# A change to a kernel

A Trainium2 kernel in raw Bass. Each change is traced through the code before it is run; then its result is given, and at the end why.

## The inputs

From the reference program:

~~~python
kernel_name = 'mk_adj_preln_d2_adj_r2_2010b6'
_drawn_inputs = setup_inputs
def setup_inputs(seed: int=0):
    np.random.seed(seed)
    _w = jnp.asarray
    def _rec_inputs():
        import jax
        import jax.numpy as jnp
        _gk = jax.random.key(seed)
        x = -0.000929 + 1 * jax.random.normal(jax.random.fold_in(_gk, 1), (8192, 64), jnp.float32)
        _a = jax.random.bernoulli(jax.random.fold_in(_gk, 2), 0.000244141, (8192, 8192))
        _a = jnp.logical_or(_a, jnp.swapaxes(_a, -1, -2))
        _a = jnp.logical_or(_a, jnp.eye(8192, dtype=bool))
        _af = _a.astype(jnp.float32)
        _af = _af * jax.random.uniform(jax.random.fold_in(_gk, 3), (8192, 8192), jnp.float32, 0.05, 1)
        adj = _af
        return (x, adj)
    x, adj = _rec_inputs()
    def _L0_gnn_setup():
        import jax, jax.numpy as jnp
        import numpy as np
        P_DROP = 0.1
        key = jax.random.key(seed)
        k1, k2, k3 = jax.random.split(key, 3)
        N, D = (8192, 64)
        x = jax.random.normal(k1, (N, D), dtype=jnp.float32)
        adj = jax.random.uniform(k2, (N, N), dtype=jnp.float32)
        u = jax.random.uniform(k3, (N, D), dtype=jnp.float32)
        return {'x': x, 'adj': adj, 'u': u}
    _L0_gnn_all = _L0_gnn_setup()
    _L0_gnn_in = {k: v for k, v in _L0_gnn_all.items() if k in ('u',)}
    del _L0_gnn_all
    def _L1_gnn_setup():
        import jax, jax.numpy as jnp
        import numpy as np
        N = 8192
        F_IN = 64
        F_OUT = 64
        key = jax.random.key(seed)
        k1, k2, k3 = jax.random.split(key, 3)
        inp = jax.random.normal(k1, (N, F_IN), dtype=jnp.float32)
        adj = jax.random.uniform(k2, (N, N), dtype=jnp.float32)
        limit = np.sqrt(6.0 / (F_IN + F_OUT)).astype(np.float32)
        W = jax.random.uniform(k3, (F_IN, F_OUT), dtype=jnp.float32, minval=-limit, maxval=limit)
        b = jnp.zeros((F_OUT,), dtype=jnp.float32)
        return {'input': inp, 'adj': adj, 'W': W, 'b': b}
    _L1_gnn_all = _L1_gnn_setup()
    _L1_gnn_in = {k: v for k, v in _L1_gnn_all.items() if k in ('W', 'b')}
    del _L1_gnn_all
    return {'x': x, 'adj': adj, 'L0_gnn_u': _L0_gnn_in['u'], 'L1_gnn_W': _L1_gnn_in['W'], 'L1_gnn_b': _L1_gnn_in['b']}
def setup_inputs(seed=0):
    import zlib
    import numpy as np
    out = dict(_drawn_inputs(seed))
    spreads = {'L1_gnn_b': (0.0, 0.1)}
    factors = {}
    for name, (base, spread) in spreads.items():
        noise = np.random.default_rng([zlib.crc32(name.encode()), seed]).standard_normal(out[name].shape)
        drawn = base * np.exp(spread * noise) if base else spread * noise
        out[name] = jnp.asarray(drawn.astype(out[name].dtype))
    for name, factor in factors.items():
        out[name] = (out[name] * factor).astype(out[name].dtype)
    return out
~~~

## The kernel

This version passes the check below. Parts that the changes do not touch are left out, as marked.

~~~python
import concourse.bass as bass
from concourse import mybir
from contextlib import ExitStack
P = 128
N = 8192
D = 64
BLK = 512
BLOCKS = N // BLK
TILES = BLK // P
HALVES = 2
HALF_BLK = BLK // HALVES
HALF_TILES = TILES // HALVES
UNITS = BLOCKS + 1
PAIRS = BLOCKS // 2
KEPT = 2
SLOTS = 15
AHEAD_ROWS, AHEAD_TO = 2, BLOCKS
SEVEN_FROM = 4
SEVEN_LOAD, SEVEN_MADE, SEVEN_SETS = 2, 3, 2
SUM_BANKS, SEVEN_BANKS = 2, 4
STEP, BLOCK_LOAD, LANDING, MARGIN, H2_LEAD, ROW_LEAD, SEVEN_OFF = 0.858, 2.49, 1.6, 8.0, 8.0, 10.0, (3.0, 6.0)
PARTS = [(0, PAIRS // 2), (PAIRS // 2, PAIRS)]
PART_OF = [n for n, (p0, p1) in enumerate(PARTS) for _ in range(p0, p1)]
TERMS = [(1, 0, 0, 0, 1), (1, 1, 0, 0, 1), (2, 0, 0, 0, 1), (2, 1, 0, 0, 1),
         (1, 0, 1, 0, 1), (1, 1, 2, 1, 1), (2, 0, 2, 1, 1), (2, 1, 2, 1, 1),
         (1, 1, 3, 0, 1), (2, 0, 1, 1, 1), (2, 1, 3, 0, 1),
         (1, 1, 3, 1, 1), (2, 0, 2, 0, 1), (2, 1, 3, 1, 1),
         (1, 1, 0, 1, -1), (2, 1, 1, 1, 1)]
SQ = 32
DROP = 0.1
EPS = 1e-05
class Load:
    def __init__(self, kind, i, k):
        self.kind, self.i, self.k = kind, i, k
        self.size = 0.5 if kind == "top" and i == 0 else 1.0
        self.first = self.until = None
    def offset(self, i):
        return i % 2 * HALF_TILES * BLK if self.kind == "top" and self.i else 0
class Item:
    def __init__(self, kind, operands, k, row=None, unit=None, tiles=range(TILES)):
        self.kind, self.operands, self.k, self.row, self.unit, self.tiles = kind, operands, k, row, unit, tiles
        self.steps = 2 if kind == "one" else 3.5 if kind == "seven" else len(tiles)
        self.needs = k + 2 if tiles.stop == TILES or k else 1
        self.sum = None
    def loads(self):
        return [load for _, loads in self.operands for load in loads]
class Sum:
    def __init__(self, p, half, n):
        self.p, self.half, self.first, self.ahead, self.seven = p, half, n, None, None
def stays(i, k):
    return k <= i // 2 * 2 + 1 + KEPT
def merged(queues, windows):
    total = sum(t.steps * STEP for q in queues for t in q)
    done, now, out = [0] * len(queues), 0.0, []
    while any(d < len(q) for d, q in zip(done, queues)):
        best = None
        for n, q in enumerate(queues):
            if done[n] == len(q):
                continue
            begin, end = windows[n][0], max(total - windows[n][1], windows[n][0] + 1.0)
            if now < begin and any(d < len(r) and now >= w[0] for d, r, w in zip(done, queues, windows)):
                continue
            at = begin + (end - begin) * (done[n] + 0.5) / len(q)
            if best is None or at < best[0]:
                best = (at, n)
        t = queues[best[1]][done[best[1]]]
        done[best[1]] += 1
        out.append(t)
        now += t.steps * STEP
    return out
class Order:
    def __init__(self):
        self.whole = {}
        self.left = [[Load("left", half, pair) for pair in range(PAIRS)] for half in range(HALVES)]
        self.top = [[Load("top", p, half) for p in range(PAIRS)] for half in range(HALVES)]
        self.waiting = []
    def operand(self, i, k):
        if i == 0:
            return i, [self.left[half][k // 2] for half in range(HALVES)]
        return i, [self.whole.setdefault((i, k), Load("whole", i, k))]
    def one(self, s, k):
        return Item("one", [self.operand(s, k)], k, s, s + 1)
    def both(self, s, k):
        return Item("seven" if s >= SEVEN_FROM else "both", [self.operand(s, k)], k, s, s + 1)
    def layer_1_of(self, s):
        far = [j for j in range(s, BLOCKS) if not stays(s, j)]
        near = [j for j in range(s, BLOCKS) if stays(s, j)]
        return [self.one(s, j) for j in far + near[::-1]]
    def layer_1_of_half(self, half):
        near = [pair for pair in range(PAIRS) if stays(0, 2 * pair)]
        far = [pair for pair in range(PAIRS) if not stays(0, 2 * pair)]
        return [Item("one", [(0, [self.left[half][pair]])], 2 * pair, 0, half)
                for pair in (near + far if half == 0 else far + near[::-1])]
    def layer_2_of(self, k, ones):
        late = []
        if k % 2 == 0:
# ... lines 97 to 101 left out
        for p in range(PAIRS - 1, -1, -1):
            if 2 * p + 1 <= k:
                if stays(2 * p, k):
                    late.append(Item("pair", [self.operand(2 * p, k), self.operand(2 * p + 1, k)], k))
                else:
                    again = [(i, [Load("again", i, k)]) for i in (2 * p, 2 * p + 1)]
                    self.waiting.append((min(k + 2, BLOCKS), Item("pair", again, k)))
        return late
    def first_rows(self):
        items, kept, more, ready, here = [], [], [], [], set()
        array = transfer = 0.0
        self.taken = set()
        for unit in range(AHEAD_ROWS + HALVES):
# ... lines 115 to 161 left out
    def items(self):
        items, left = self.first_rows()
        for s in range(AHEAD_ROWS + 1, BLOCKS + 1):
            ones = self.layer_1_of(s)
            both = left + [self.both(s, j) for j in range(s - 1) if s < BLOCKS and (s, j) not in self.taken]
            left = []
            late = self.layer_2_of(s - 1, ones)
            again = [t for at, t in self.waiting if at <= s]
            if s == BLOCKS:
                items += [t for t in again if t.k < s - 1] + late + [t for t in again if t.k == s - 1]
            else:
                work = STEP * sum(t.steps for t in ones + both + late)
                loads = BLOCK_LOAD * (len(ones) + len(both) + 1)
                again = again[:max(0, int((0.97 * work - loads) / (2 * BLOCK_LOAD - 4 * STEP * 0.97)))]
                items += merged([both, ones, again, late], [SEVEN_OFF, (0, 0), (0, 0), (ROW_LEAD, 0)])
            self.waiting = [w for w in self.waiting if w[1] not in again]
        assert not self.waiting
        return items
def plan():
    items = Order().items()
# ... lines 182 to 196 left out
        load.before, load.arrived = holder[load.slot], 16 * count[load.slot]
# ... lines 198 to 203 left out
        t.nth, t.set = n, n % SEVEN_SETS
        t.at = max(t.n - SEVEN_MADE, t.loads()[0].released, sevens[n - SEVEN_SETS].n if n >= SEVEN_SETS else 0)
        assert t.at < t.n
    unit_items = {m: [[], []] for m in range(UNITS)}
    for n, t in enumerate(items):
        if t.unit is not None:
            for half in range(2):
                if t.kind == "one" or (t.kind == "both" and half != t.row % 2) or (t.kind == "mix" and half == 1):
                    unit_items[t.unit][half].append(n)
    unit_first = {m: {half: h[0] for half, h in enumerate(halves) if h} for m, halves in unit_items.items()}
    unit_last = {m: {half: h[-1] for half, h in enumerate(halves) if h} for m, halves in unit_items.items()}
    unit_end = {max(t.n for t in items if t.unit == m): m for m in range(UNITS)}
    sums, row_sum = [], {}
    for n, t in enumerate(items):
# ... lines 218 to 225 left out
            t.sum.ahead = t.row
            sums.append(t.sum)
        elif t.kind in ("both", "seven"):
            if t.row not in row_sum:
                row_sum[t.row] = Sum(t.row // 2, t.row % 2, n)
                row_sum[t.row].seven = t.row if t.kind == "seven" else None
                sums.append(row_sum[t.row])
            t.sum = row_sum[t.row]
        if t.sum is not None:
            t.sum.last = n
    done, ahead_done, opened, seven_done = 0, {}, set(), {}
    for q in sorted(sums, key=lambda q: q.last):
        q.earlier = done
        halves = {(q.p, half) for half in ((0, 1) if q.half is None else (q.half,))}
        assert not halves & opened or halves <= opened
        q.opens = not halves & opened
        opened |= halves
        done += len(TERMS) if q.seven is not None else 1 if q.ahead is None else 2
        q.done = done
# ... lines 245 to 256 left out
        q.bank = min(range(SUM_BANKS if q.last >= sevens[0].n else len(bank_free)), key=lambda b: bank_free[b])
        assert bank_free[q.bank] < q.first, "more open sums than banks"
        q.before = bank_of[q.bank]
# ... lines 260 to 265 left out
def bass_gnn(nc, x, adj, u, wb, out):
    f32 = mybir.dt.float32
    ALU, ACT, AX = mybir.AluOpType, mybir.ActivationFunctionType, mybir.AxisListType
# ... lines 269 to 273 left out
    END = len(items)
    assert sorted(ahead_done) == list(range(1, BLOCKS))
    last = items[-1]
    assert last.kind == "pair" and last.sum.first == last.sum.last == END - 1 and finals[-1] == last.sum.p
    def last_bank(part):
        return (last.sum.bank + part) % SUM_BANKS
    def nodes_of(part):
        return slice(part * BLK // 2, (part + 1) * BLK // 2)
    def row_of(m):
        return max(0, m - 1)
    def tile_of(k, j):
        return (k // 2 * TILES + j) * 2 + k % 2
    def unit_tiles(m):
        tiles = width(m) // P
        at = tile_of(row_of(m), m * HALF_TILES if m < HALVES else 0)
        return slice(at, at + 2 * tiles - 1, 2)
    def width(m):
        return HALF_BLK if m < HALVES else BLK
    with ExitStack() as ctx:
        def sb(name, shape, dt=f32):
            return ctx.enter_context(nc.sbuf_tensor(name, shape, dt))
        def sem(name):
            return ctx.enter_context(nc.semaphore(name))
        blocks = sb("blocks", [P, SLOTS, TILES * BLK])
        features = sb("features", [P, N // P, 2 * D])
        x1 = sb("x1", [P, PAIRS, BLK])
        acc = sb("acc", [P, PAIRS, BLK])
# ... lines 301 to 315 left out
        row_sums = ctx.enter_context(nc.psum_tensor("row_sums", [P, 2, BLK], f32))
        banks = ctx.enter_context(nc.psum_tensor("banks", [P, SUM_BANKS + SEVEN_BANKS, BLK], f32))
# ... lines 318 to 338 left out
        seven_made = sem("seven_made")
        seven_mixed = sem("seven_mixed")
# ... lines 341 to 343 left out
        sum_added = sem("sum_added")
# ... lines 345 to 349 left out
        rows_ready = sem("rows_ready")
        stored = sem("stored")
        block = ctx.enter_context(nc.Block())
        def final_banks(n):
            at = SUM_BANKS + n % 2 * 2
            return banks[:, at:at + 2, :]
        def quarter(t, nodes, tiles):
            tile_rows = blocks[:, t.loads()[0].slot, :].rearrange("p (t n) -> p t n", n=BLK)
            return tile_rows[:, tiles * 2:tiles * 2 + 2, nodes * HALF_BLK:(nodes + 1) * HALF_BLK]
        def features_of(t, tiles, layer):
            at = tile_of(t.k, 2 * tiles)
            return features[:, at:at + 3:2, (layer - 1) * D:layer * D]
        def x1_half(s):
            return slice((1 - s % 2) * D, (2 - s % 2) * D)
        def x1_of(m):
            s, half = row_of(m), m % HALVES if m < HALVES else 0
            return x1[x1_half(s), s // 2, half * HALF_BLK:half * HALF_BLK + width(m)]
        def x_centred_of(p):
            return centred[p % len(centred)]
        def pair_tiles(p):
            return slice(2 * p * TILES, (2 * p + 2) * TILES)
        @block.sync
        def _(sp):
            for n, (p0, p1) in enumerate(PARTS):
                t = slice(2 * p0 * TILES, 2 * p1 * TILES)
                sp.dma_start(x1[:, p0:p1, :], x[:, p0:p1, :]).then_inc(x_arrived[n], 16)
                sp.dma_start(u_sb[:, t, :], u[:, t, :]).then_inc(u_arrived[n], 16)
            for load in loads:
                if load.before is not None:
                    sp.wait_ge(used, load.before.until + 1)
                slot, i, k = load.slot, load.i, load.k
                if load.kind == "left":
                    to, of = blocks[:, slot, :], adj[i * PAIRS + k, :, :]
                elif load.kind == "top" and i == 0:
                    at = HALF_TILES * BLK
                    to, of = blocks[:, slot, 0:at], adj[BLOCKS, :, k * at:(k + 1) * at]
                elif load.kind == "top":
                    to, of = blocks[:, slot, :], adj[(2 * i + k) * BLOCKS, :, :]
                elif i == 0:
                    to = blocks[:, slot, :].rearrange("p (h c) -> p h c", h=HALVES)
                    of = adj[0:BLOCKS].rearrange("(h a) p (b c) -> a b p h c", h=HALVES, b=2)[k // 2, k % 2]
                else:
                    to, of = blocks[:, slot, :], adj[i * BLOCKS + k, :, :]
                sp.dma_start(to, of).then_inc(block_arrived[slot], 16)
            for n, p in enumerate(finals[:-1]):
                sp.wait_ge(rows_ready, 2 * n + 2)
                sp.wait_ge(finished_taken, n + 1)
                sp.dma_start(out[:, p, :], x1[:, p, :]).then_inc(stored, 16)
            for part in range(2):
                sp.wait_ge(finished_taken, PAIRS + part)
                sp.dma_start(out[:, last.sum.p, nodes_of(part)], x1[:, last.sum.p, nodes_of(part)])\
                    .then_inc(stored, 16)
            sp.wait_ge(stored, 16 * (PAIRS + 1))
        @block.gpsimd
        def _(pool):
            nc.gpsimd.memset(eps[:, 0:1], EPS).then_inc(cleared, 1)
            nc.gpsimd.memset(eps[:, 1:2], (1.0 - DROP) ** 2 * EPS).then_inc(cleared, 1)
            pool.dma_start(w_twice[0:D, :], wb).then_inc(weights_arrived, 16)
            pool.dma_start(w_twice[D:P, :], wb).then_inc(weights_arrived, 16)
            nc.gpsimd.memset(centring[:, :], 0.0).then_inc(centring_made, 1)
            pool.wait_ge(centring_made, 1)
            for n in range(2):
                half = centring[(1 - n) * D:(2 - n) * D, n * D:(n + 1) * D]
                nc.gpsimd.memset(half, -1.0 / D).then_inc(centring_made, 1)
            for n in range(2):
                pool.wait_ge(centring_made, 3 + n)
                nc.gpsimd.affine_select(out=centring[:, :], in_=centring[:, :], compare_op=ALU.not_equal,
                                        fill=1.0 - 1.0 / D, base=(2 * n - 1) * D, pattern=[[-1, 2 * D]],
                                        channel_multiplier=1).then_inc(centring_made, 1)
            for t in sevens:
                b11, b12, b21, b22 = (features_of(t, tiles, layer) for tiles in range(2) for layer in (1, 2))
                t1, t2, t3, t4 = (mixed[:, t.set, n, :, :] for n in range(4))
                pool.wait_ge(h2_ready, t.needs)
                if t.nth >= SEVEN_SETS:
                    pool.wait_ge(used, sevens[t.nth - SEVEN_SETS].n + 1)
                nc.gpsimd.tensor_tensor(t1, b12, b11, ALU.subtract).then_inc(seven_mixed, 1)
                nc.gpsimd.tensor_tensor(t3, b22, b12, ALU.subtract).then_inc(seven_mixed, 1)
                pool.wait_ge(seven_mixed, 4 * t.nth + 1)
                nc.gpsimd.tensor_tensor(t2, b22, t1, ALU.subtract).then_inc(seven_mixed, 1)
                pool.wait_ge(seven_mixed, 4 * t.nth + 3)
                nc.gpsimd.tensor_tensor(t4, t2, b21, ALU.subtract).then_inc(seven_mixed, 1)
        @block.scalar
        def _(act):
            def squares_x(p):
                act.wait_ge(x_centred, p + 1)
                nc.scalar.activation(features[:, pair_tiles(p), D:2 * D], x_centred_of(p), ACT.Square)\
                    .then_inc(x_squared, 1)
            def deviation_x(p):
                t = pair_tiles(p)
                act.wait_ge(x_summed, p + 1)
                nc.scalar.activation(dev[:, t], square[:, t], ACT.Sqrt, bias=eps[:, 1:2],
                                     scale=(1.0 - DROP) ** 2 / D).then_inc(x_dev, 1)
            act.wait_ge(cleared, 2)
            nc.scalar.activation(dev[:, 0:1], eps[:, 0:1], ACT.Sqrt).then_inc(warm, 1)
            act.wait_ge(warm, 1)
            for p in range(PAIRS):
                squares_x(p)
                deviation_x(p)
            for m in range(UNITS):
                s = row_of(m)
                tiles = width(m) // P
                base = x1_half(s).start + SQ
                part = row_sums[base:base + SQ, m % 2, 0:width(m)].rearrange("p (t a f) -> p t a f", t=tiles, f=SQ)
                act.wait_ge(row_turned, m + 1)
                if m:
                    act.wait_ge(h2_ready, m)
                for a in range(P // SQ):
                    nc.scalar.activation(turned[a * SQ:(a + 1) * SQ, 0:tiles, SQ:D], part[:, :, a, :], ACT.Copy)\
                        .then_inc(row_placed_act, 1)
                if m == 0:
                    act.wait_ge(weights_arrived, 32)
                nc.scalar.activation(x1_of(m), x1_of(m), ACT.Identity, bias=bias[x1_half(s), :]).then_inc(biased, 1)
                act.wait_ge(h2_summed, m + 1)
                nc.scalar.activation(dev2[:, 0:tiles], square2[:, 0:tiles], ACT.Sqrt, bias=eps[:, 0:1], scale=1.0 / D)\
                    .then_inc(h2_dev, 1)
        @block.vector
        def _(dve):
            def sum_squares_x(p):
                t = pair_tiles(p)
                dve.wait_ge(x_squared, p + 1)
                nc.vector.tensor_reduce(square[:, t], features[:, t, D:2 * D], AX.X, ALU.add).then_inc(x_summed, 1)
            def scale_x(p):
                t = pair_tiles(p)
                dve.wait_ge(x_dev, p + 1)
                nc.vector.reciprocal(square[:, t], dev[:, t]).then_inc(x_scale, 1)
                dve.wait_ge(x_scale, p + 1)
                dve.wait_ge(u_arrived[PART_OF[p]], 16)
                nc.vector.scalar_tensor_tensor(
                    out=u_sb[:, t, :], in0=u_sb[:, t, :], scalar=DROP,
                    in1=square[:, t].unsqueeze(2).to_broadcast([P, 2 * TILES, D]), op0=ALU.is_ge, op1=ALU.mult)\
                    .then_inc(keep_scaled, 1)
            def drop_x(p):
                dve.wait_ge(keep_scaled, p + 1)
                nc.vector.scalar_tensor_tensor(
                    out=features[:, pair_tiles(p), 0:D], in0=x_centred_of(p), scalar=0.0,
                    in1=u_sb[:, pair_tiles(p), :], op0=ALU.max, op1=ALU.mult).then_inc(xd_ready, 1)
            h2_steps, row_steps = [0], [0]
            def link2(instruction):
                h2_steps[0] += 1
                instruction.then_inc(h2_step, 1)
                dve.wait_ge(h2_step, h2_steps[0])
            def unit_of_layer_1(m):
# ... lines 492 to 511 left out
                for a in range(P // SQ):
                    nc.vector.tensor_copy(turned[a * SQ:(a + 1) * SQ, 0:tiles, 0:SQ], part[:, :, a, :])\
                        .then_inc(row_placed, 1)
                dve.wait_ge(row_placed, (m + 1) * (P // SQ))
                dve.wait_ge(row_placed_act, (m + 1) * (P // SQ))
                link2(nc.vector.tensor_reduce(mean, mine, AX.X, ALU.add))
                link2(nc.vector.scalar_tensor_tensor(out=centre, in0=mean.unsqueeze(2).to_broadcast(shape),
                                                     scalar=-1.0 / D, in1=mine, op0=ALU.mult, op1=ALU.add))
                link2(nc.vector.tensor_tensor(power, centre, centre, ALU.mult))
                nc.vector.tensor_reduce(var, power, AX.X, ALU.add).then_inc(h2_summed, 1)
                dve.wait_ge(h2_dev, m + 1)
                link2(nc.vector.reciprocal(var, std))
                nc.vector.scalar_tensor_tensor(
# ... lines 525 to 527 left out
            def make_quarters(t):
                a11, a12, a21, a22 = (quarter(t, nodes, tiles) for nodes in range(2) for tiles in range(2))
                s1, s2, s4 = (quarters[:, t.set, n, :, :] for n in range(3))
                dve.wait_ge(block_arrived[t.loads()[0].slot], t.loads()[0].arrived)
                if t.nth >= SEVEN_SETS:
                    dve.wait_ge(used, sevens[t.nth - SEVEN_SETS].n + 1)
                nc.vector.tensor_tensor(s1, a21, a22, ALU.add).then_inc(seven_made, 1)
                dve.wait_ge(seven_made, 4 * t.nth + 1)
                nc.vector.tensor_tensor(s2, s1, a11, ALU.subtract).then_inc(seven_made, 1)
                dve.wait_ge(seven_made, 4 * t.nth + 2)
                nc.vector.tensor_tensor(s4, a12, s2, ALU.subtract).then_inc(seven_made, 1)
                nc.vector.tensor_tensor(a21, a11, a21, ALU.subtract).then_inc(seven_made, 1)
            def add_seven(q):
                dve.wait_ge(used, q.last + 1)
                done = {}
                for n, (layer, nodes, bank, half, sign) in enumerate(TERMS):
                    dve.wait_ge(sum_added, q.earlier + done.get((layer, nodes), 0))
                    done[layer, nodes] = n + 1
                    at = q.half if layer == 2 else 1 - q.half
                    to = (acc if layer == 2 else x1)[at * D:(at + 1) * D, q.p, nodes_of(nodes)]
                    nc.vector.tensor_tensor(to, to, banks[half * D:(half + 1) * D, SUM_BANKS + bank, 0:HALF_BLK],
                                            ALU.add if sign > 0 else ALU.subtract).then_inc(sum_added, 1)
            def add_sum(q):
                at = slice(0, P) if q.half is None else slice(q.half * D, (q.half + 1) * D)
                dve.wait_ge(used, q.last + 1)
                if q.earlier:
                    dve.wait_ge(sum_added, q.earlier)
                else:
                    dve.wait_ge(xd_ready, PAIRS)
                mine = acc[at, q.p, :]
                if q.opens:
                    nc.vector.tensor_copy(mine, banks[at, q.bank, :]).then_inc(sum_added, 1)
                else:
                    nc.vector.tensor_tensor(mine, mine, banks[at, q.bank, :], ALU.add).then_inc(sum_added, 1)
                if q.ahead is not None:
                    at = slice((1 - q.half) * D, (2 - q.half) * D)
                    mine = x1[at, q.p, :]
                    nc.vector.tensor_tensor(mine, mine, banks[at, q.bank, :], ALU.add).then_inc(sum_added, 1)
            def pair_of_rows(p):
                n = final_of[p]
                bank, half = final_banks(n), BLK // 2
                dve.wait_ge(finished_ready, n + 1)
                if n == 0:
                    dve.wait_ge(biased, UNITS)
                left, right = x1[:, p, 0:half], x1[:, p, half:BLK]
                nc.vector.tensor_tensor(left, left, bank[:, 0, 0:half], ALU.add).then_inc(rows_ready, 1)
                nc.vector.tensor_tensor(right[0:D, :], right[0:D, :], bank[D:P, 1, 0:half], ALU.add)\
                    .then_inc(rows_ready, 1)
                nc.vector.tensor_tensor(right[D:P, :], right[D:P, :], bank[0:D, 1, 0:half], ALU.add)\
                    .then_inc(finished_taken, 1)
            for p in range(PAIRS + 1):
                if p < PAIRS:
# ... lines 580 to 583 left out
            def add_last(part):
                dve.wait_ge(last_summed, part + 1)
                dve.wait_ge(sum_added, last.sum.earlier + part)
                mine = acc[:, last.sum.p, nodes_of(part)]
                nc.vector.tensor_tensor(mine, mine, banks[:, last_bank(part), nodes_of(part)], ALU.add)\
                    .then_inc(sum_added, 1)
            def last_pair_of_rows(part):
                mine = x1[:, last.sum.p, nodes_of(part)]
                dve.wait_ge(finished_ready, PAIRS + part)
                nc.vector.tensor_tensor(mine, mine, final_banks(PAIRS - 1 + part)[:, 0, 0:BLK // 2], ALU.add)\
                    .then_inc(finished_taken, 1)
            for n in range(END - 1):
                if n in closing:
# ... lines 597 to 611 left out
        def _(pe):
            def arrived(t):
                for load in t.loads():
                    if load.first == t.n:
                        pe.wait_ge(block_arrived[load.slot], load.arrived)
            def pieces(operand, k, j):
                i, loads = operand
                if i:
                    at = loads[0].offset(i) + (j % HALF_TILES if loads[0].kind == "top" else j) * BLK
                    return [(slice(0, BLK), blocks[:, loads[0].slot, at:at + BLK])]
                found = []
                for half in range(HALVES):
                    at = ((half if loads[0].kind == "again" else k % 2) * TILES + j) * HALF_BLK
                    slot = loads[half if loads[0].kind == "left" else 0].slot
                    found.append((slice(half * HALF_BLK, (half + 1) * HALF_BLK), blocks[:, slot, at:at + HALF_BLK]))
                return found
            def layer_1(t, operand, k, j, half, first, last):
                at = slice(half * D, (half + 1) * D)
                (nodes, tile), = pieces(operand, k, j)
                return nc.tensor.matmul(row_sums[at, t.unit % 2, nodes], features[:, tile_of(k, j), 0:D], tile,
                                        start=first and t.n == unit_first[t.unit][half],
                                        stop=last and t.n == unit_last[t.unit][half])
            def layer_1_of_half_row(t):
                load = t.operands[0][1][0]
                for j in range(2 * TILES):
                    half, at = j % 2, j * HALF_BLK
                    done = nc.tensor.matmul(row_sums[half * D:(half + 1) * D, t.unit % 2, 0:HALF_BLK],
                                            features[:, tile_of(t.k + j // TILES, j % TILES), 0:D],
                                            blocks[:, load.slot, at:at + HALF_BLK],
                                            start=j < 2 and t.n == unit_first[t.unit][half],
                                            stop=j >= 2 * TILES - 2 and t.n == unit_last[t.unit][half])
                return done
            def layer_1_ahead(t, j, half):
                at = slice(half * D, (half + 1) * D)
                (nodes, tile), = pieces(t.operands[0], t.k, j)
                return nc.tensor.matmul(banks[at, t.sum.bank, nodes], features[:, tile_of(t.k, j), 0:D], tile,
                                        start=j == t.tiles[0], stop=j == t.tiles[-1])
            def layer_2(t, operand, j, half):
                at = slice(half * D, (half + 1) * D)
                (nodes, tile), = pieces(operand, t.k, j)
                return nc.tensor.matmul(banks[at, t.sum.bank, nodes], features[:, tile_of(t.k, j), D:2 * D], tile,
                                        start=t.n == t.sum.first and j == t.tiles[0],
                                        stop=t.n == t.sum.last and j == t.tiles[-1])
            def layer_2_of_row_0(t, n):
                for q in (2 * n, 2 * n + 1):
                    part, j = divmod(q, TILES)
                    nodes, tile = pieces(t.operands[0], t.k, j)[part]
                    nc.tensor.matmul(banks[0:D, t.sum.bank, nodes], features[:, tile_of(t.k, j), D:2 * D], tile,
                                     start=j == 0, stop=j == TILES - 1)
            def seven(t):
                a11, a12, s3, a22 = (quarter(t, nodes, tiles) for nodes in range(2) for tiles in range(2))
                s1, s2, s4 = (quarters[:, t.set, n, :, :] for n in range(3))
                b11, b12, b21, b22 = (features_of(t, tiles, layer) for tiles in range(2) for layer in (1, 2))
                t1, t2, t3, t4 = (mixed[:, t.set, n, :, :] for n in range(4))
                opens, closes = t.n == t.sum.first, t.n == t.sum.last
                def product(bank, half, of, by, j, only=False):
                    return nc.tensor.matmul(banks[half * D:(half + 1) * D, SUM_BANKS + bank, 0:HALF_BLK], by[:, j, :],
                                            of[:, j, :], start=opens and (only or j == 0),
                                            stop=closes and (only or j == 1))
                def products(bank, left, right):
                    for j in range(2):
                        product(bank, 0, *left, j)
                        product(bank, 1, *right, j)
                pe.wait_ge(seven_mixed, 4 * t.nth + 4)
                products(0, (a11, b11), (a22, t4))
                pe.wait_ge(seven_made, 4 * t.nth + 1)
                products(1, (a12, b21), (s1, t1))
                pe.wait_ge(seven_made, 4 * t.nth + 3)
                products(2, (s4, b22), (s2, t2))
                pe.wait_ge(seven_made, 4 * t.nth + 4)
                product(3, 0, s3, t3, 0, only=True)
                return product(3, 1, s3, t3, 1, only=True)
            def lower(t, j):
                if t.operands[0][0] == 0:
                    layer_2_of_row_0(t, j)
                else:
                    layer_2(t, t.operands[0], j, 0)
            def multiply(t):
                s, m = t.row, t.unit
                if m is not None and m >= 2 and t.n == min(unit_first[m].values()):
                    pe.wait_ge(row_placed, (m - 1) * (P // SQ))
                    pe.wait_ge(row_placed_act, (m - 1) * (P // SQ))
                if s == 0:
                    pe.wait_ge(xd_ready, t.k // 2 + 1)
                if t.sum is not None:
                    pe.wait_ge(h2_ready, t.needs)
                    if t.n == t.sum.first and t.sum.before is not None:
                        pe.wait_ge(sum_added, t.sum.before.done)
                arrived(t)
                if s == 0:
# ... lines 702 to 704 left out
                else:
                    for j in t.tiles:
                        if t.kind == "one":
                            done = layer_1(t, t.operands[0], t.k, j, j % 2, j < 2, j >= TILES - 2)
                        elif t.kind == "both":
                            layer_1(t, t.operands[0], t.k, j, 1 - s % 2, j == 0, j == TILES - 1)
                            done = layer_2(t, t.operands[0], j, s % 2)
                        elif t.kind == "ahead":
                            layer_1_ahead(t, j, 1 - s % 2)
# ... lines 714 to 716 left out
                            done = layer_2(t, t.operands[1], j, 1)
                        else:
                            lower(t, j)
                            done = layer_1(t, t.operands[1], t.k1, j, 1, j == 0, j == TILES - 1)
                done.then_inc(used, 1)
            def finish(n, r, c, bank, acc_of):
                return nc.tensor.matmul(final_banks(n)[c * D:(c + 1) * D, bank, 0:acc_of.shape[1]],
                                        w_twice[r * D:(r + 1) * D, 0:D], acc_of, start=True, stop=True)
            def finish_pair(p):
                n = final_of[p]
                if n == 0:
                    pe.wait_ge(weights_arrived, 32)
                    pe.wait_ge(sum_added, max(seven_done.values()))
                if n >= 2:
                    pe.wait_ge(rows_ready, 2 * (n - 1))
                    pe.wait_ge(finished_taken, n - 1)
                pe.wait_ge(sum_added, closing[pair_end[p]].done)
                for bank in range(2):
                    for r in range(2):
                        done = finish(n, r, 1 - r if bank == 0 else r, bank,
                                      acc[r * D:(r + 1) * D, p, bank * BLK // 2:(bank + 1) * BLK // 2])
                done.then_inc(finished_ready, 1)
            def multiply_last(part):
                if part == 0:
                    pe.wait_ge(h2_ready, last.needs)
                    pe.wait_ge(sum_added, last.sum.before.done)
                    arrived(last)
                else:
                    pe.wait_ge(sum_added, last.sum.earlier)
                for j in range(TILES):
                    for half in range(2):
                        for nodes, tile in pieces(last.operands[half], last.k, j):
                            if nodes.stop - nodes.start == BLK:
                                tile = tile[:, nodes_of(part)]
                            elif nodes != nodes_of(part):
                                continue
                            done = nc.tensor.matmul(banks[half * D:(half + 1) * D, last_bank(part), nodes_of(part)],
                                                    features[:, tile_of(last.k, j), D:2 * D], tile,
                                                    start=j == 0, stop=j == TILES - 1)
                done.then_inc(last_summed, 1)
            def finish_last(part):
                pe.wait_ge(rows_ready, 2 * (PAIRS - 2 + part))
                pe.wait_ge(finished_taken, PAIRS - 2 + part)
                pe.wait_ge(sum_added, last.sum.earlier + 1 + part)
                for r in range(2):
                    done = finish(PAIRS - 1 + part, r, 1 - r, 0, acc[r * D:(r + 1) * D, last.sum.p, nodes_of(part)])
                done.then_inc(finished_ready, 1)
# ... lines 764 to 782 left out
def kernel(x, adj, L0_gnn_u, L1_gnn_W, L1_gnn_b):
# ... lines 784 to 786 left out
    def by_partition(a):
        return np.ascontiguousarray(np.asarray(a).reshape(PAIRS, 2, TILES, P, D).transpose(3, 0, 2, 1, 4))
    blocks = np.asarray(adj).reshape(BLOCKS, BLK, BLOCKS, TILES, P).transpose(0, 2, 4, 3, 1)
    left = blocks[0].reshape(PAIRS, 2, P, TILES, HALVES, HALF_BLK).transpose(4, 0, 2, 1, 3, 5)
# ... lines 791 to 800 left out
    args = [nc.dram_tensor(f"in_{name}", a.shape, mybir.dt.from_np(a.dtype), kind="ExternalInput").ap()
            for name, a in arrays.items()]
    out = nc.dram_tensor("out", (P, PAIRS, BLK), mybir.dt.float32, kind="ExternalOutput").ap()
# ... lines 804 to 808 left out
~~~

## The check

Each version is built for the chip and then run in the instruction-level simulator with its race detector on. The run must end, and the outputs must be finite and agree with the reference within bounds. A version can fail by a data race, a semaphore race, a deadlock, NaN or inf, wrong values, a read of memory that it has not written, or a refusal by the build. The simulator fills memory that was never written with NaN and refuses most reads of bytes that still belong to an earlier tile.

## Change 1, to the kernel above

~~~diff
--- before.py
+++ after.py
@@ -17,15 +17,15 @@
 AHEAD_ROWS, AHEAD_TO = 2, BLOCKS
 SEVEN_FROM = 4
 SEVEN_LOAD, SEVEN_MADE, SEVEN_SETS = 2, 3, 2
-SUM_BANKS, SEVEN_BANKS = 2, 4
-STEP, BLOCK_LOAD, LANDING, MARGIN, H2_LEAD, ROW_LEAD, SEVEN_OFF = 0.858, 2.49, 1.6, 8.0, 8.0, 10.0, (3.0, 6.0)
+SUM_BANKS, SEVEN_BANKS = 4, 2
+STEP, BLOCK_LOAD, LANDING, MARGIN, H2_LEAD, SEVEN_OFF, LATE_OFF = 0.858, 2.49, 1.6, 8.0, 8.0, (12.0, 8.0), (14.0, 30.0)
 PARTS = [(0, PAIRS // 2), (PAIRS // 2, PAIRS)]
 PART_OF = [n for n, (p0, p1) in enumerate(PARTS) for _ in range(p0, p1)]
-TERMS = [(1, 0, 0, 0, 1), (1, 1, 0, 0, 1), (2, 0, 0, 0, 1), (2, 1, 0, 0, 1),
-         (1, 0, 1, 0, 1), (1, 1, 2, 1, 1), (2, 0, 2, 1, 1), (2, 1, 2, 1, 1),
-         (1, 1, 3, 0, 1), (2, 0, 1, 1, 1), (2, 1, 3, 0, 1),
-         (1, 1, 3, 1, 1), (2, 0, 2, 0, 1), (2, 1, 3, 1, 1),
-         (1, 1, 0, 1, -1), (2, 1, 1, 1, 1)]
+A11_B11, S2_T2, S1_T1, S4_B22, S3_T3 = (0, 0, 0), (0, 0, 1), (1, 0, 0), (0, 1, 0), (0, 1, 1)
+BOTH_NODES = 2
+TERMS = [(1, BOTH_NODES, A11_B11, True), (1, 1, S2_T2, True), (1, 1, S3_T3, True),
+         (2, BOTH_NODES, A11_B11, True), (2, BOTH_NODES, S1_T1, True), (2, BOTH_NODES, S2_T2, True),
+         (2, BOTH_NODES, S4_B22, False)]
 SQ = 32
 DROP = 0.1
 EPS = 1e-05
@@ -81,7 +81,8 @@
     def one(self, s, k):
         return Item("one", [self.operand(s, k)], k, s, s + 1)
     def both(self, s, k):
-        return Item("seven" if s >= SEVEN_FROM else "both", [self.operand(s, k)], k, s, s + 1)
+        whole = s < SEVEN_FROM or (s, k) == (BLOCKS - 1, BLOCKS - 2)
+        return Item("both" if whole else "seven", [self.operand(s, k)], k, s, s + 1)
     def layer_1_of(self, s):
         far = [j for j in range(s, BLOCKS) if not stays(s, j)]
         near = [j for j in range(s, BLOCKS) if stays(s, j)]
@@ -173,7 +174,7 @@
                 work = STEP * sum(t.steps for t in ones + both + late)
                 loads = BLOCK_LOAD * (len(ones) + len(both) + 1)
                 again = again[:max(0, int((0.97 * work - loads) / (2 * BLOCK_LOAD - 4 * STEP * 0.97)))]
-                items += merged([both, ones, again, late], [SEVEN_OFF, (0, 0), (0, 0), (ROW_LEAD, 0)])
+                items += merged([both, ones, again, late], [SEVEN_OFF, (0, 0), (0, 0), LATE_OFF])
             self.waiting = [w for w in self.waiting if w[1] not in again]
         assert not self.waiting
         return items
@@ -208,7 +209,8 @@
     for n, t in enumerate(items):
         if t.unit is not None:
             for half in range(2):
-                if t.kind == "one" or (t.kind == "both" and half != t.row % 2) or (t.kind == "mix" and half == 1):
+                if t.kind in ("one", "seven") or (t.kind == "both" and half != t.row % 2) \
+                        or (t.kind == "mix" and half == 1):
                     unit_items[t.unit][half].append(n)
     unit_first = {m: {half: h[0] for half, h in enumerate(halves) if h} for m, halves in unit_items.items()}
     unit_last = {m: {half: h[-1] for half, h in enumerate(halves) if h} for m, halves in unit_items.items()}
@@ -226,11 +228,11 @@
             t.sum.ahead = t.row
             sums.append(t.sum)
         elif t.kind in ("both", "seven"):
-            if t.row not in row_sum:
-                row_sum[t.row] = Sum(t.row // 2, t.row % 2, n)
-                row_sum[t.row].seven = t.row if t.kind == "seven" else None
-                sums.append(row_sum[t.row])
-            t.sum = row_sum[t.row]
+            if (t.row, t.kind) not in row_sum:
+                row_sum[t.row, t.kind] = Sum(t.row // 2, t.row % 2, n)
+                row_sum[t.row, t.kind].seven = t.row if t.kind == "seven" else None
+                sums.append(row_sum[t.row, t.kind])
+            t.sum = row_sum[t.row, t.kind]
         if t.sum is not None:
             t.sum.last = n
     done, ahead_done, opened, seven_done = 0, {}, set(), {}
@@ -351,8 +353,7 @@
         stored = sem("stored")
         block = ctx.enter_context(nc.Block())
         def final_banks(n):
-            at = SUM_BANKS + n % 2 * 2
-            return banks[:, at:at + 2, :]
+            return row_sums if n % 2 else banks[:, SUM_BANKS:SUM_BANKS + 2, :]
         def quarter(t, nodes, tiles):
             tile_rows = blocks[:, t.loads()[0].slot, :].rearrange("p (t n) -> p t n", n=BLK)
             return tile_rows[:, tiles * 2:tiles * 2 + 2, nodes * HALF_BLK:(nodes + 1) * HALF_BLK]
@@ -427,7 +428,7 @@
                 pool.wait_ge(seven_mixed, 4 * t.nth + 1)
                 nc.gpsimd.tensor_tensor(t2, b22, t1, ALU.subtract).then_inc(seven_mixed, 1)
                 pool.wait_ge(seven_mixed, 4 * t.nth + 3)
-                nc.gpsimd.tensor_tensor(t4, t2, b21, ALU.subtract).then_inc(seven_mixed, 1)
+                nc.gpsimd.tensor_tensor(t4, b21, t2, ALU.subtract).then_inc(seven_mixed, 1)
         @block.scalar
         def _(act):
             def squares_x(p):
@@ -532,21 +533,27 @@
                 if t.nth >= SEVEN_SETS:
                     dve.wait_ge(used, sevens[t.nth - SEVEN_SETS].n + 1)
                 nc.vector.tensor_tensor(s1, a21, a22, ALU.add).then_inc(seven_made, 1)
+                nc.vector.tensor_tensor(a21, a11, a21, ALU.subtract).then_inc(seven_made, 1)
                 dve.wait_ge(seven_made, 4 * t.nth + 1)
                 nc.vector.tensor_tensor(s2, s1, a11, ALU.subtract).then_inc(seven_made, 1)
-                dve.wait_ge(seven_made, 4 * t.nth + 2)
+                dve.wait_ge(seven_made, 4 * t.nth + 3)
                 nc.vector.tensor_tensor(s4, a12, s2, ALU.subtract).then_inc(seven_made, 1)
-                nc.vector.tensor_tensor(a21, a11, a21, ALU.subtract).then_inc(seven_made, 1)
             def add_seven(q):
                 dve.wait_ge(used, q.last + 1)
-                done = {}
-                for n, (layer, nodes, bank, half, sign) in enumerate(TERMS):
-                    dve.wait_ge(sum_added, q.earlier + done.get((layer, nodes), 0))
-                    done[layer, nodes] = n + 1
+                for n, (layer, nodes, (bank, half, column), shared) in enumerate(TERMS):
+                    if n == 0:
+                        dve.wait_ge(sum_added, q.earlier)
+                    elif TERMS[n - 1][0] == layer:
+                        dve.wait_ge(sum_added, q.earlier + n)
                     at = q.half if layer == 2 else 1 - q.half
-                    to = (acc if layer == 2 else x1)[at * D:(at + 1) * D, q.p, nodes_of(nodes)]
-                    nc.vector.tensor_tensor(to, to, banks[half * D:(half + 1) * D, SUM_BANKS + bank, 0:HALF_BLK],
-                                            ALU.add if sign > 0 else ALU.subtract).then_inc(sum_added, 1)
+                    to = (acc if layer == 2 else x1)[at * D:(at + 1) * D, q.p, :]
+                    found = banks[half * D:(half + 1) * D, SUM_BANKS + bank, :]
+                    if nodes != BOTH_NODES:
+                        to, found = to[:, nodes_of(nodes)], found[:, nodes_of(column)]
+                    elif shared:
+                        to = to.rearrange("p (h c) -> p h c", h=2)
+                        found = found[:, nodes_of(column)].unsqueeze(1).to_broadcast([D, 2, HALF_BLK])
+                    nc.vector.tensor_tensor(to, to, found, ALU.add).then_inc(sum_added, 1)
             def add_sum(q):
                 at = slice(0, P) if q.half is None else slice(q.half * D, (q.half + 1) * D)
                 dve.wait_ge(used, q.last + 1)
@@ -625,12 +632,14 @@
                     slot = loads[half if loads[0].kind == "left" else 0].slot
                     found.append((slice(half * HALF_BLK, (half + 1) * HALF_BLK), blocks[:, slot, at:at + HALF_BLK]))
                 return found
-            def layer_1(t, operand, k, j, half, first, last):
+            started = {(m, half): False for m in range(UNITS) for half in range(2)}
+            def layer_1(t, operand, k, j, half, last):
                 at = slice(half * D, (half + 1) * D)
                 (nodes, tile), = pieces(operand, k, j)
+                start, started[t.unit, half] = not started[t.unit, half], True
                 return nc.tensor.matmul(row_sums[at, t.unit % 2, nodes], features[:, tile_of(k, j), 0:D], tile,
-                                        start=first and t.n == unit_first[t.unit][half],
-                                        stop=last and t.n == unit_last[t.unit][half])
+                                        start=start, stop=last and t.n == unit_last[t.unit][half],
+                                        skip_group_check=t.row >= SEVEN_FROM)
             def layer_1_of_half_row(t):
                 load = t.operands[0][1][0]
                 for j in range(2 * TILES):
@@ -664,23 +673,31 @@
                 b11, b12, b21, b22 = (features_of(t, tiles, layer) for tiles in range(2) for layer in (1, 2))
                 t1, t2, t3, t4 = (mixed[:, t.set, n, :, :] for n in range(4))
                 opens, closes = t.n == t.sum.first, t.n == t.sum.last
-                def product(bank, half, of, by, j, only=False):
-                    return nc.tensor.matmul(banks[half * D:(half + 1) * D, SUM_BANKS + bank, 0:HALF_BLK], by[:, j, :],
-                                            of[:, j, :], start=opens and (only or j == 0),
-                                            stop=closes and (only or j == 1))
-                def products(bank, left, right):
-                    for j in range(2):
-                        product(bank, 0, *left, j)
-                        product(bank, 1, *right, j)
+                def product(to, of, by, j, first=False):
+                    bank, half, column = to
+                    return nc.tensor.matmul(banks[half * D:(half + 1) * D, SUM_BANKS + bank, nodes_of(column)],
+                                            by[:, j, :], of[:, j, :], start=opens and first and j == 0,
+                                            stop=closes and j == 1, skip_group_check=True)
+                def of_layer_1(half, nodes, of, by, j):
+                    nc.tensor.matmul(row_sums[half * D:(half + 1) * D, t.unit % 2, nodes_of(nodes)], by[:, j, :],
+                                     of[:, j, :], start=not started[t.unit, half], stop=t.n == unit_last[t.unit][half],
+                                     skip_group_check=True)
+                    started[t.unit, half] = True
                 pe.wait_ge(seven_mixed, 4 * t.nth + 4)
-                products(0, (a11, b11), (a22, t4))
-                pe.wait_ge(seven_made, 4 * t.nth + 1)
-                products(1, (a12, b21), (s1, t1))
-                pe.wait_ge(seven_made, 4 * t.nth + 3)
-                products(2, (s4, b22), (s2, t2))
+                for j in range(2):
+                    product(A11_B11, a11, b11, j, first=True)
+                    of_layer_1(1, 1, a22, t4, j)
+                for j in range(2):
+                    of_layer_1(j, 0, a12, b21, j)
+                pe.wait_ge(seven_made, 4 * t.nth + 2)
+                for j in range(2):
+                    product(S1_T1, s1, t1, j, first=True)
+                    product(S3_T3, s3, t3, j, first=True)
                 pe.wait_ge(seven_made, 4 * t.nth + 4)
-                product(3, 0, s3, t3, 0, only=True)
-                return product(3, 1, s3, t3, 1, only=True)
+                for j in range(2):
+                    product(S2_T2, s2, t2, j)
+                    done = product(S4_B22, s4, b22, j)
+                return done
             def lower(t, j):
                 if t.operands[0][0] == 0:
                     layer_2_of_row_0(t, j)
@@ -705,9 +722,9 @@
                 else:
                     for j in t.tiles:
                         if t.kind == "one":
-                            done = layer_1(t, t.operands[0], t.k, j, j % 2, j < 2, j >= TILES - 2)
+                            done = layer_1(t, t.operands[0], t.k, j, j % 2, j >= TILES - 2)
                         elif t.kind == "both":
-                            layer_1(t, t.operands[0], t.k, j, 1 - s % 2, j == 0, j == TILES - 1)
+                            layer_1(t, t.operands[0], t.k, j, 1 - s % 2, j == TILES - 1)
                             done = layer_2(t, t.operands[0], j, s % 2)
                         elif t.kind == "ahead":
                             layer_1_ahead(t, j, 1 - s % 2)
@@ -717,7 +734,7 @@
                             done = layer_2(t, t.operands[1], j, 1)
                         else:
                             lower(t, j)
-                            done = layer_1(t, t.operands[1], t.k1, j, 1, j == 0, j == TILES - 1)
+                            done = layer_1(t, t.operands[1], t.k1, j, 1, j == TILES - 1)
                 done.then_inc(used, 1)
             def finish(n, r, c, bank, acc_of):
                 return nc.tensor.matmul(final_banks(n)[c * D:(c + 1) * D, bank, 0:acc_of.shape[1]],
@@ -731,10 +748,10 @@
                     pe.wait_ge(rows_ready, 2 * (n - 1))
                     pe.wait_ge(finished_taken, n - 1)
                 pe.wait_ge(sum_added, closing[pair_end[p]].done)
-                for bank in range(2):
+                for part in range(2):
                     for r in range(2):
-                        done = finish(n, r, 1 - r if bank == 0 else r, bank,
-                                      acc[r * D:(r + 1) * D, p, bank * BLK // 2:(bank + 1) * BLK // 2])
+                        done = finish(n, r, 1 - r if part == 0 else r, part,
+                                      acc[r * D:(r + 1) * D, p, nodes_of(part)])
                 done.then_inc(finished_ready, 1)
             def multiply_last(part):
                 if part == 0:
~~~

### Trace

1. The hunks, in order.
- Constants: `SUM_BANKS, SEVEN_BANKS = 4, 2`; `ROW_LEAD` goes, `LATE_OFF` comes; `TERMS` shrinks from 16 to 7 entries.
- `both`: item (15, 14) becomes kind "both".
- `merged`: new windows.
- `unit_items`: sevens count in both halves of a unit.
- Sums: keyed by (row, kind).
- `final_banks`: odd n uses `row_sums`, even n uses banks 4 and 5.
- GpSimd: t4 changes sign.
- `make_quarters`: the write of a21 moves to second place. `add_seven` is rewritten.
- `layer_1`: start comes from `started`.
- `seven`: two products go to `row_sums`, five to banks 4 and 5.
- Callers and `finish_pair`: signatures and `nodes_of`.

2. Algebra. Is every product in the right output? With t1=b12-b11, t2=b22-t1, t3=b22-b12, s1=a21+a22, s2=s1-a11, s3=a11-a21 and s4=a12-s2, the outputs are:
- layer 1 nodes 0 = a11b11 + a12b21
- layer 1 nodes 1 = a11b11 + s2t2 + s3t3 + a22(b21-t2)
- layer 2 nodes 0 = a11b11 + s2t2 + s1t1 + s4b22
- layer 2 nodes 1 = a11b11 + s2t2 + s1t1 + s3t3

`TERMS` gives layer 1 a11b11 on both node halves, then s2t2 and s3t3 on nodes 1. `of_layer_1(1, 1, a22, t4, j)` and `of_layer_1(j, 0, a12, b21, j)` supply the rest. The new t4 is b21-t2, so its plus sign is right. Layer 2 takes three shared terms and then bank 0 half 1 whole, whose column 0 is s4b22 and column 1 is s3t3. All four agree.

3. Start bits in banks 4 and 5. The Trainium skill's PSUM page says that a first-flag matmul clears the bits of the whole 2 KiB bank on its quadrants, and that a later unflagged write overwrites where bits are clear. Does a late start destroy a neighbour?
- Bank 4 half 0: A11_B11 j=0 starts; S2_T2 follows without start, so j=0 overwrites and j=1 adds.
- Bank 4 half 1: S3_T3 starts before S4_B22 is issued, and S4_B22 has no start.
- Bank 5 half 0: S1_T1 starts alone.

In later items `opens` is false and everything adds. Halves are 64 partitions, so quadrants stay separate. Nothing is wiped.

4. Start bits in `row_sums`. For a unit whose first item is a seven, half 1 starts at a22t4 j=0 (columns 256..511) and half 0 at a12b21 j=0 (columns 0..255). The other columns are clear. The next matmul for half 1 in that seven is a22t4 j=1, which adds; then a12b21 j=1 writes columns 0..255 of half 1 and overwrites clear bits. A "one" later adds where set and overwrites where clear. Row s below 15 always has the "one" at j=s, four tiles with `j % 2`, so both halves get all 512 columns. In row 15 the "both" adds to half 0. Units 0 and 1 use `layer_1_of_half_row`, never `layer_1`, so `started` does not miss them.

5. Reuse of a `row_sums` bank. Unit 7 writes bank 1, last used by unit 5. The wait is `pe.wait_ge(row_placed, (m - 1) * (P // SQ))` = 24 with the same for ACT, at `min(unit_first[m].values())`. Since sevens now enter `unit_items`, the minimum covers the first seven, and 24 means that units 0..5 are placed. `unit_last` now takes in the sevens, so DVE waits for sevens too. Other reads in `unit_of_layer_1` are in lines left out. Could this wait hang? Items of unit m are in iteration m-1, after those of unit m-2, so the printed order has no cycle.

6. `seven_made`. For nth 0: s1 gives 1, s3 gives 2, s2 gives 3, s4 gives 4. PE waits 2 before s1 and s3, 4 before s2 and s4. DVE waits 1 before reading s1 and 3 before reading s2. For nth 5 the same with base 20. All increments come from one strict FIFO engine. The counts agree.

7. The moved `nc.vector.tensor_tensor(a21, a11, a21, ALU.subtract)` directly follows s1, which reads a21, with no wait. Is this a race? It is a write after a read on one engine, not a read of fresh data. The VectorE page says that the next op does not start until the pipe empties, and that this fails only as a visibility fence for read-after-write. Any early start would still trail s1's reads in the same address order; with two tensor inputs there is no split-port mode. The data is sound; a detector stricter than queue order remains a small risk. s2 and s4 do not read a21, and PE does not read it before the wait of 2.

8. `add_seven` chain. With q.earlier = E: n=0 waits E; n=1 waits E+1; n=2 waits E+2; n=3 changes to `acc` with no new wait, but E already orders the earlier `acc` writes; n=4, 5, 6 wait E+4, E+5, E+6. Seven increments match `len(TERMS)` in `done`. Shapes: `to` [64, 2, 256], `found` a [64, 256] slice broadcast to [64, 2, 256]. The unshared term is [64, 512]. There is one PSUM input per instruction and fp32 output to SBUF, which is legal.

9. GpSimd: t4 reads t2 after the wait of 4·nth+3 and reads b21 under `h2_ready`. Only operand order changed.

10. Two sums for row 15. The "seven" sum adds 7 and the "both" sum 1, each with its own `last`; `opened` holds (7, 1) after the first, so the second adds. `q.bank` for the "both" is in 0..3. The seven branch of the bank assignment and `seven_done` are partly left out, as is the hazard of early sums in banks 4 and 5. Four ordinary banks loosen the printed assertion.

11. Final banks. n=0 uses banks 4 and 5 after `max(seven_done.values())`. n=1 uses `row_sums`: is it free? A pair ends at k=15, whose item waited for `h2_ready` 17 = UNITS; placement waits on both engines precede the last h2. n=3 waits `rows_ready` 4 and `finished_taken` 2, so n=1 is consumed. n=7 (`row_sums`) waits 12 and 6, covering n=5; n=8 (banks 4, 5) waits 14 and 7, covering n=6. Each half and bank gets one started matmul, 256 columns.

12. `last_bank(1)` is the next of four banks; `pe.wait_ge(sum_added, last.sum.earlier)` means that every earlier sum is read. Part 0 keeps `before.done`.

13. Builder matters. `t.row >= SEVEN_FROM` needs a row on "mix" items, made in lines left out; the printed `unit_items` test uses `t.row` only for "both", so this stays unseen. `LATE_OFF` reorders the late items within an iteration; pair sums for k=s-1 follow the row sums of iteration s-1, so the `halves <= opened` assertion keeps its order in the printed parts.

14. Weighing. No printed line gives a certain fault. The riskiest new access is the in-place write of a21 right behind s1, closed by the VectorE's in-order start after the pipe empties. Next are sevens writing `row_sums`, closed by the `row_placed` waits at the enlarged `unit_first`. The forecast is a pass, with the remaining doubt on the detector's view of that write and on the hidden planning lines.

Verdict before the run: it passes the check (chance of passing: 80 in 100).

### Result

The version passed the check. It also gave the right result on a Trainium2 chip.

## Why change 1 passed

A near version failed with a data race:

~~~text
PsumBankConflict: PSUM bank conflict (core 0): PE WRITE(banks) and the earlier PE WRITE(banks) both use PSUM bank 6, partitions 0-31, and nothing orders them: the earlier instruction is PE instruction #2692 and engine PE is only synchronized with PE instructions through #2682. PSUM collision: two Tensor Engine matmuls from different row tiles (stationary operands at SBUF partitions 64 and 0, tiling mode 64x64) write the same PSUM bank quadrant (partitions 0-63 and 0-63) without ordering. The PE array runs different row tiles of one tiling mode concurrently; on trn2 this is NRT error 1004 (PSUM_COLLISION) at 4 or more fp32 columns per matmul and silently wrong sums at 1-2 columns.
[cut]
~~~

From that version to this one (the hunks that bear on the fault; one other is left out):

~~~diff
--- before.py
+++ after.py
@@ -353,6 +353,6 @@
         stored = sem("stored")
         block = ctx.enter_context(nc.Block())
-        def final_bank(n):
-            return banks[:, SUM_BANKS + n % 2, :]
+        def final_banks(n):
+            return row_sums if n % 2 else banks[:, SUM_BANKS:SUM_BANKS + 2, :]
         def quarter(t, nodes, tiles):
             tile_rows = blocks[:, t.loads()[0].slot, :].rearrange("p (t n) -> p t n", n=BLK)
@@ -573,13 +573,13 @@
             def pair_of_rows(p):
                 n = final_of[p]
-                bank, half = final_bank(n), BLK // 2
+                bank, half = final_banks(n), BLK // 2
                 dve.wait_ge(finished_ready, n + 1)
                 if n == 0:
                     dve.wait_ge(biased, UNITS)
                 left, right = x1[:, p, 0:half], x1[:, p, half:BLK]
-                nc.vector.tensor_tensor(left, left, bank[:, 0:half], ALU.add).then_inc(rows_ready, 1)
-                nc.vector.tensor_tensor(right[0:D, :], right[0:D, :], bank[D:P, half:BLK], ALU.add)\
+                nc.vector.tensor_tensor(left, left, bank[:, 0, 0:half], ALU.add).then_inc(rows_ready, 1)
+                nc.vector.tensor_tensor(right[0:D, :], right[0:D, :], bank[D:P, 1, 0:half], ALU.add)\
                     .then_inc(rows_ready, 1)
-                nc.vector.tensor_tensor(right[D:P, :], right[D:P, :], bank[0:D, half:BLK], ALU.add)\
+                nc.vector.tensor_tensor(right[D:P, :], right[D:P, :], bank[0:D, 1, 0:half], ALU.add)\
                     .then_inc(finished_taken, 1)
             for p in range(PAIRS + 1):
@@ -737,6 +737,6 @@
                             done = layer_1(t, t.operands[1], t.k1, j, 1, j == TILES - 1)
                 done.then_inc(used, 1)
-            def finish(n, r, c, column, acc_of):
-                return nc.tensor.matmul(final_bank(n)[c * D:(c + 1) * D, nodes_of(column)],
+            def finish(n, r, c, bank, acc_of):
+                return nc.tensor.matmul(final_banks(n)[c * D:(c + 1) * D, bank, 0:acc_of.shape[1]],
                                         w_twice[r * D:(r + 1) * D, 0:D], acc_of, start=True, stop=True)
             def finish_pair(p):
~~~

The place that could most easily have broken is the final product. In `finish_pair` each output half of 64 partitions gets two matmuls, one with its stationary operand at partition 0 and one at partition 64: `1 - r if part == 0 else r`. The part 0, `r` = 1 matmul writes partitions 0-63 from row tile 64; the next, part 1 with `r` = 0, writes partitions 0-63 from row tile 0.

Here `final_banks(n)[c * D:(c + 1) * D, bank, 0:acc_of.shape[1]]` puts the two parts in two banks, so within one bank the row tiles reach different 64-partition halves. The near version used `final_bank(n)` with `nodes_of(column)`: different columns of one bank. Its message reports bank 6, operands at partitions 64 and 0, outputs both 0-63; likely this pair, at an even n, with `banks` index 4 after the two banks of `row_sums`.

The rule is in the message and in the PSUM page: matmuls from different row tiles of one tiling mode may not write one bank quadrant unordered, and separate columns do not help. With `SEVEN_BANKS` at 2, the second pair of banks comes from `row_sums`. Its reuse is held back by `h2_ready`, then by `rows_ready` and `finished_taken`.

The trace in hindsight. The outcome was right, but the trace never named the row-tile hazard. Step 11 holds the fact that closes it, "Each half and bank gets one started matmul", used there only as a count.

Step 7 is false in "this fails only as a visibility fence for read-after-write": the VectorE page also says that a next op that is not held starts earlier, so the pipe-empty rule alone does not close the a21 write. Step 14 repeats that closure. The pass settles the detector's view of that write; the separate chip run gave the right result, which proves no general ordering.

The counts of steps 5, 6, 8, 11 and 12 hold on recount. Steps 5, 10 and 13 rested partly on left-out lines; the pass settles them for this build.

To carry over. When a change gives final products fewer PSUM banks or moves them, list for each matmul the stationary operand's start partition, output bank and output partitions. Two different row tiles of one tiling mode on one bank quadrant need ordering, or separate banks or quadrants, even at disjoint columns.
